# A change to a kernel

A Trainium2 kernel in raw Bass. Each change is traced through the code before it is run; then its result is given, and at the end why.

## The inputs

From the reference program:

~~~python
kernel_name = 'mk_flamingo_gated_d2_seqx_r8_72f58e'
~~~

The reference program's inputs, by name, type and shape:

~~~text
x: float32 [8, 128, 512]
ctx_4096: float32 [8, 128, 512]
mask_SxS2_bk0: bool [128, 128]
g_xattn: float32 [2]
g_ffn: float32 [2]
L0_ffn_lora_A: float32 [8, 16, 512]
L0_ffn_lora_B: float32 [8, 512, 16]
L0_ffn_W: float32 [512, 512]
L0_ffn_bias: float32 [512]
L0_ffn_lora_weights: float32 [8]
L1_xattn_w_q: float32 [512, 512]
L1_xattn_w_k: float32 [128, 512]
L1_xattn_w_v: float32 [128, 512]
L1_xattn_w_out: float32 [512, 512]
L1_ffn_A: float32 [64, 16, 512]
L1_ffn_B: float32 [64, 512, 16]
L1_ffn_Wr: float32 [64, 512]
~~~

## The kernel

This version passes the check below. Parts that the changes do not touch are left out, as marked.

~~~python
from contextlib import ExitStack
import numpy as np
import concourse.bass as bass
from concourse import mybir
F32 = mybir.dt.float32
BF16 = mybir.dt.bfloat16
F32R = mybir.dt.float32r
ALU = mybir.AluOpType
ACT = mybir.ActivationFunctionType
AX = mybir.AxisListType.X
B, S, D = 8, 128, 512
P = 128
C = D // P
PAIRS = B // 2
EPS = 1e-5
DELAYS = 9
TAKEN = -2.0 ** 127
# ... lines 18 to 20 left out
HEADS, GROUPS, DH = 32, 8, 16
HPG = HEADS // GROUPS
PAIRS_G = GROUPS // 2
VW = DH + 1
SLOTS = (0, 1, 0), (0, 0, 1)
TOP_ROW = 3 * 32
STACK = TOP_ROW + 4
EXPERTS, TOPK, RANK = 64, 16, 16
# ... lines 29 to 56 left out
MATS = list(transform_matrices())
def flamingo_kernel(nc, x, ctx_in, mask, mask_t, gates, w_base, lora_a, lora_b, lora_w, bias, wq, wk, wv, wo,
                    moe_a, moe_b, w_router, mats, parity, out):
    with ExitStack() as st:
        def sb(name, shape, dt=F32):
            return st.enter_context(nc.sbuf_tensor(name, shape, dt))
        def sem(name):
            return st.enter_context(nc.semaphore(name))
        def sems(name):
            return [sem(f"{name}{u}") for u in (0, 1)]
        X = sb("X", [P, B, D])
        stats = sb("stats", [P, B, 2])
        rstd = sb("rstd", [P, B])
        ident = sb("ident", [P, P])[:]
        ident_bf = sb("ident_bf", [P, P], BF16)
        mask_u8 = sb("mask_u8", [P, 2, S], mybir.dt.uint8)
        never = sb("never", [P, 2, S], BF16)
        par = sb("par", [P, 4])
        g_in = sb("g_in", [P, 4])
        tg = sb("tg", [P, 4])
        WQ = sb("WQ", [P, 2, C, D], F32R)
        WK = sb("WK", [P, 2, C, P], F32R)
        WV = sb("WV", [P, 2, C, P], F32R)
        WO = sb("WO", [P, 2, C, D], F32R)
        raw = sb("raw", [P, 4 * D])
        zero_eps = sb("zero_eps", [P, 2])
        neg_half = sb("neg_half", [P, 1])
        ctx_s = sb("ctx_s", [P, 2, D])
        xn = sb("xn", [P, 2, D])
# ... lines 86 to 90 left out
        def sb1(name, shape, dt=F32):
            return early.enter_context(nc.sbuf_tensor(name, shape, dt))
        M = sb1("M", [P, len(MATS), S])
        mat = {n: M[:, k, :] for k, n in enumerate(MATS)}
        W0 = sb1("W0", [P, C, D])
        W0p = sb1("W0p", [P, 2, C, D], F32R)
        xT2 = sb1("xT2", [P, 2, 2, C, P], F32R)
        xn2 = sb1("xn2", [P, 2, D])
        LA = sb1("LA", [P, D])
# ... lines 100 to 105 stand in the diff
        spec = [[products[:, u, k, :] for k in range(4)] for u in (0, 1)]
        x_plus_bias = [spectra[:, u, 0, :] for u in (0, 1)]
        less = sb1("less", [P, 2, 2, C, S + FILL])
        expc = sb1("expc", [P, 2, C, S])
        kept = sb1("kept", [P, 2, C, S])
        wts = sb1("wts", [P, 2, C, S])
        wT = sb1("wT", [P, 2, D])
        top9 = sb1("top9", [P, 2, C, DELAYS])
        nxt = sb1("nxt", [P, 2, C, 8])
        ninth = sb1("ninth", [P, 2, C, 8])
        ntop = sb1("ntop", [P, 2, C])
        vals = sb1("vals", [P, 2, C, DELAYS])
        vsum = sb1("vsum", [P, 2, 2, C])
        early.close()
        MA = sb("MA", [P, 2, C, KR], F32R)
        MB = sb("MB", [P, 2, KC, D], F32R)
        WR = sb("WR", [P, 2, C, EXPERTS], F32R)
        cT = sb("cT", [P, C, 2, 2, P], F32R)
        qp = sb("qp", [P, 2, 2, HPG, S], F32R)
        kp = sb("kp", [P, 2, 2, 2, S], F32R)
        kf = sb("kf", [P, 2, 2, S])
        qst = sb("qst", [P, 2, PAIRS_G, D], F32R)
# ... lines 128 to 131 left out
        ET = sb("ET", [P, 4, HPG, S])
# ... lines 133 to 138 left out
        re, rk, G = (ctx_s[:, :, k * EXPERTS:(k + 1) * EXPERTS] for k in (2, 3, 4))
        rt = ctx_s[:, :, 5 * EXPERTS:5 * EXPERTS + 16].rearrange("p u (k e) -> p u k e", k=2)
        rs = ctx_s[:, :, 5 * EXPERTS + 16:5 * EXPERTS + 20]
        q_turn = nc.dram_tensor("q_turn", (P, 2, 2, HPG * S), F32, kind="Internal").ap()
# ... lines 143 to 150 stand in the diff
        bn_done = [sem(f"bn_done{p}") for p in range(4)]
        mv_done = [sem(f"mv_done{p}") for p in range(4)]
        stats_done = [sem(f"stats_done{p}") for p in range(4)]
        rstd_done = [sem(f"rstd_done{p}") for p in range(4)]
        normed = [sem(f"normed{p}") for p in range(4)]
        x_new = [sems(f"x_new{p}_") for p in range(4)]
        a_mm, cyc_mm, cT_mm = sem("a_mm"), sem("cyc_mm"), sems("cT_mm")
        half_mm, cyc_twice, half_twice = sems("half_mm"), sems("cyc_twice"), sems("half_twice")
        cyc_out, half_out = sem("cyc_out"), sem("half_out")
        corr_prod, corr_mm = sem("corr_prod"), sem("corr_mm")
        top8, neg_top, less8, next8, ninth_set = (sem(n) for n in ("top8", "neg_top", "less8", "next8", "ninth_set"))
        less9, kept_mask, vals_sub, vals_exp = (sem(n) for n in ("less9", "kept_mask", "vals_sub", "vals_exp"))
        exp_c, vals_sum, inv_sum, w_built = (sem(n) for n in ("exp_c", "vals_sum", "inv_sum", "w_built"))
        wt_mm, wt_out, we_mm, wo_mm, spec_prod, inv_mm = (sem(n) for n in ("wt_mm", "wt_out", "we_mm", "wo_mm", "spec_prod", "inv_mm"))
        lora_mm, lora_folded, w0_high, w0_low = (sem(n) for n in ("lora_mm", "lora_folded", "w0_high", "w0_low"))
        x_bias = sem("x_bias")
        xT_mm = [sem(f"xT_mm{p}") for p in range(4)]
        xT_high = [sem(f"xT_high{p}") for p in range(4)]
        xT_low = [sem(f"xT_low{p}") for p in range(4)]
        y_mm = sem("y_mm")
        cT_high, cT_low, q_mm, q_high, q_low, k_mm, v_mm, k_set, k_high, k_low, v_set = (
            sem(n) for n in ("cT_high", "cT_low", "q_mm", "q_high", "q_low", "k_mm", "v_mm", "k_set", "k_high", "k_low", "v_set"))
        ones_set = sem("ones_set")
        stacked, maxima_in = sems("stacked"), sems("maxima_in")
        q_away, k_away = sem("q_away"), sem("k_away")
        score_mm, row_max, mT_mm, mT_high, mT_low = (sem(n) for n in ("score_mm", "row_max", "mT_mm", "mT_high", "mT_low"))
        less_mm, probs, av_mm = (sem(n) for n in ("less_mm", "probs", "av_mm"))
        inv_den, att_set, aT_mm, aT_high, aT_low, o_mm = (
            sem(n) for n in ("inv_den", "att_set", "aT_mm", "aT_high", "aT_low", "o_mm"))
        r_mm, h_mm, r_top, r_less, r_top2, r_less2, r_neg, r_exp, r_kept, r_sum, r_inv, gate_set = (
            sem(n) for n in ("r_mm", "h_mm", "r_top", "r_less", "r_top2", "r_less2", "r_neg", "r_exp",
# ... lines 182 to 193 stand in the diff
        MAX_BANKS = 8
        MAX_FIRST = 4
        MAX_STEPS = 0, 1
        MAX_TURN = 3
# ... lines 198 to 214 stand in the diff
                sp.dma_start(B2s[u][1:HALF], B2s[u][HALF + 1:S]).then_inc(cyc_twice[u], 16)
                sp.dma_start(B2s[u][0:1], ctx_in[b, S - 1:S]).then_inc(cyc_twice[u], 16)
                sp.wait_ge(half_out, 2 * b + 2)
                sp.dma_start(C1s[u][HALF:S], C1s[u][0:HALF]).then_inc(half_twice[u], 16)
                sp.dma_start(C2s[u][0:HALF], C2s[u][HALF:S]).then_inc(half_twice[u], 16)
            with sp.Fori(0, PAIRS - 1) as i:
                for u in (0, 1):
                    both_halves(2 * i + u, u)
                    sp.dma_start(ctx_s[:, u, :], ctx_in[2 * i + u + 2]).then_inc(ctx_ld[u], 16)
            for u in (0, 1):
                both_halves(B - 2 + u, u)
# ... lines 226 to 235 stand in the diff
                        after_group(u)
                    for slot, part in enumerate(SLOTS[0]):
                        sp.dma_start(qst[32 * slot:32 * slot + 32, u, :, :].bitcast(F32),
                                     q_turn.rearrange("(r p) w u n -> w u p r n", p=32)[part, u]).then_inc(stacked[u], 16)
                    if u == 0:
                        sp.wait_ge(k_away, 16 * pair + 16)
                    for slot, part in enumerate(SLOTS[1]):
                        sp.dma_start(kst[32 * slot:32 * slot + 32, u, :, :, :].rearrange("p r e n -> p r (e n)").bitcast(F32),
                                     k_turn.rearrange("(r p) w u n -> w u p r n", p=32)[part, u]).then_inc(stacked[u], 16)
            def maxima(i, u):
                sp.wait_ge(mT_low, 2 * i + u + 1)
                for e in (0, 1):
                    for part in (0, 1):
                        row = TOP_ROW + 2 * e + part
                        sp.dma_start(qst[row:row + 1, u, :, :].rearrange("p r (j n) -> p (r j) n", j=HPG).bitcast(F32),
# ... lines 251 to 253 left out
            with sp.Fori(0, PAIRS - 1) as i:
                for u in (0, 1):
                    sp.wait_ge(cT_mm[u], i + 1)
                    sp.dma_start(ctx_s[:, u, :], ctx_in[2 * i + u + 2]).then_inc(ctx_ld[u], 16)
                maxima(i, 1)
                stack(i + 1, lambda u: sp.wait_ge(less_mm, STEPS * i + GROUPS * (u + 1)))
                maxima(i + 1, 0)
            maxima(PAIRS - 1, 1)
            with sp.Fori(0, PAIRS) as i:
                for u in (0, 1):
                    sp.wait_ge(x_new[3][u], i + 2)
                    sp.dma_start(out[2 * i + u], X[:, 2 * i + u, :]).then_inc(stored, 16)
            sp.wait_ge(stored, 16 * B)
        @block.gpsimd
        def _(pool):
# ... lines 269 to 271 left out
            g.memset(neg_half[:], -0.5).then_inc(consts_set, 1)
            g.memset(less[:], STAND_IN).then_inc(consts_set, 1)
            g.memset(ninth[:], STAND_IN).then_inc(consts_set, 1)
            pool.wait_ge(consts_set, 5)
            def inverse_std(p, b, u):
                pool.wait_ge(stats_done[p], b + 1)
                pool.wait_ge(consts_set, 5)
                g.tensor_tensor(rstd[:, bass.ds(b, 1)], stats[:, b, 1:2], neg_half[:], ALU.pow).then_inc(rstd_done[p], 1)
            for b in range(B):
                pool.wait_ge(stats_done[0], b + 1)
                g.tensor_tensor(rstd[:, b:b + 1], stats[:, b, 1:2], neg_half[:], ALU.pow).then_inc(rstd_done[0], 1)
            def split(n):
# ... lines 284 to 290 stand in the diff
                if gate is not None:
                    g.tensor_scalar(w, w, tg[:, gate:gate + 1], factor, ALU.mult, ALU.mult).then_inc(raw_scaled, 1)
                    pool.wait_ge(raw_scaled, scales + 1)
                g.tensor_copy(parts[:, 0], w).then_inc(raw_high, 1)
                pool.wait_ge(raw_high, n + 1)
                g.tensor_tensor(parts[:, 1], w, parts[:, 0].bitcast(F32), ALU.subtract).then_inc(raw_split, 1)
            pool.wait_ge(tanh_done, 1)
            pool.wait_ge(lora_in, 16 * 5)
            g.tensor_scalar(lw[:, 1:2], lw[:, 0:1], tg[:, 1:2], 2.0, ALU.mult, ALU.mult).then_inc(scaled, 1)
            pool.wait_ge(scaled, 1)
# ... lines 301 to 314 stand in the diff
            with pool.Fori(0, PAIRS) as i:
                for u in (0, 1):
                    pool.wait_ge(x_new[1][u], i + 1)
                    pool.wait_ge(consts_set, 5)
                    g.tensor_tensor(x_plus_bias[u], X[:, 2 * i + u, :], BI[:], ALU.add).then_inc(x_bias, 1)
                for u in (0, 1):
# ... lines 321 to 327 stand in the diff
                    inverse_std(3, 2 * i + u, u)
        @block.scalar
# ... lines 330 to 336 stand in the diff
            act.dma_start(W0[:], w_base).then_inc(lora_in, 16)
            act.dma_start(LA[:], lora_a).then_inc(lora_in, 16)
            act.dma_start(LB[:], lora_b).then_inc(lora_in, 16)
# ... lines 340 to 342 left out
            a.activation(tg[:], g_in[:], ACT.Tanh).then_inc(tanh_done, 1)
            def copy(dst, src):
                return a.activation(dst, src, ACT.Copy)
            def spectra_out(b, u, i):
                k = 4 * u
                act.wait_ge(cyc_mm, b + 1)
                copy(B1s[u][0:HALF + 1], bank[0:HALF + 1, k + 3, :]).then_inc(cyc_out, 1)
                copy(B2s[u][HALF:S], bank[HALF:S, k + 3, :]).then_inc(cyc_out, 1)
# ... lines 351 to 356 stand in the diff
                act.wait_ge(less8, C * b + C)
                for c in range(C):
                    a.activation(expc[:, u, c, :], bank[:, k + 0, c * S:(c + 1) * S], ACT.Exp,
# ... lines 360 to 362 left out
            def weights_turned(b, u):
                act.wait_ge(wt_mm, b + 1)
                copy(wT[:, u, :], bank[:, 4 * u + 2, :]).then_inc(wt_out, 1)
# ... lines 366 to 368 left out
            with act.Fori(0, PAIRS - 1) as i:
                for u in (0, 1):
                    b = 2 * i + u
                    weights_turned(b, u)
# ... lines 373 to 385 stand in the diff
                elif item == "c":
                    act.wait_ge(cT_mm[n], pair + 1)
                    copy(cT[:, :, 0, n, :], o.rearrange("p (c n) -> p c n", c=C)).then_inc(cT_high, 1)
                elif item == "q":
                    act.wait_ge(q_mm, 2 * pair + n + 1)
                    for u in (0, 1):
                        copy(qp[:, 0, u, 2 * n:2 * n + 2, :],
                             o.rearrange("p (j u n) -> p j u n", j=2, u=2)[:, :, u, :]).then_inc(q_high, 1)
                elif item == "k":
                    act.wait_ge(k_set, 2 * pair + 2)
# ... lines 396 to 402 stand in the diff
                    turned_high(2 * i + u + 1, 1 - u)
            for b in range(B // 2, B):
                if b + 1 < B:
                    turned_high(b + 1, 1 - b % 2)
                for item in FIRST[b]:
                    ahead_high(0, *item)
            def experts_high(b, u):
                act.wait_ge(xT_mm[3], b + 1)
                copy(xT[:, u, 0, :, :], bank[:, 4 * u, :]).then_inc(xT_high[3], 1)
# ... lines 412 to 418 left out
            def attention(i, ahead):
                for s in range(STEPS):
# ... lines 421 to 423 left out
                    a.activation(ET[:, s % 4, :, :], bank[:, LESS_RING[s % 2], :], ACT.Exp,
# ... lines 425 to 429 left out
                    if s == 12:
                        act.wait_ge(aT_mm, 2 * i + 1)
                        copy(aT[:, 0, 0, :, :], bank[:, SPARE, :]).then_inc(aT_high, 1)
# ... lines 433 to 435 left out
                copy(aT[:, 1, 0, :, :], bank[:, SPARE, :]).then_inc(aT_high, 1)
# ... lines 437 to 443 left out
            attention(PAIRS - 1, False)
            def turned_gated_high(b, u):
                for q in (0, 1):
                    act.wait_ge(hT_mm, 2 * b + q + 1)
                    copy(hT[u][:, 0, 4 * q:4 * q + 4, :], bank[:, 4 * u + q, :]).then_inc(hT_high, 1)
            with act.Fori(0, PAIRS - 1) as i:
# ... lines 450 to 454 left out
            experts_high(B - 1, 1)
            turned_gated_high(B - 2, 0)
            router_exp(B - 1, 1)
            turned_gated_high(B - 1, 1)
        @block.vector
        def _(dve):
# ... lines 461 to 463 left out
            def token_stats(p, b, u):
                settle()
                v.bn_stats(bn[:, u, :], X[:, b, :]).then_inc(bn_done[p], 1)
# ... lines 467 to 470 left out
                v.tensor_tensor(stats[:, b, :], mv[:, u, :], zero_eps[:], ALU.add).then_inc(stats_done[p], 1)
            def low(dst, whole, high):
                return v.tensor_tensor(dst, whole, high.bitcast(F32), ALU.subtract)
            def normalise(p, b, u):
                dve.wait_ge(rstd_done[p], b + 1)
# ... lines 476 to 500 stand in the diff
                settle()
                for c in range(C):
                    v.max(top9[:, u, c, 0:8], corr[:, c, :]).then_inc(top8, 1)
                dve.wait_ge(top8, C * b + C)
                v.tensor_scalar(ntop[:, u, :], top9[:, u, :, 0], -1.0, None, ALU.mult).then_inc(neg_top, 1)
                for c in range(C):
                    v.match_replace(less[:, u, 0, c, 0:S], top9[:, u, c, 0:8], corr[:, c, :], TAKEN).then_inc(less8, 1)
# ... lines 508 to 515 left out
                v.tensor_tensor(vals[:, u, :, :], top9[:, u, :, :],
                                ntop[:, u, :].unsqueeze(2).broadcast_to([P, C, DELAYS]), ALU.add).then_inc(vals_sub, 1)
            def delay_weights(b, u):
                dve.wait_ge(vals_sub, b + 1)
                settle()
                for c in range(C):
                    v.match_replace(less[:, u, 1, c, :], ninth[:, u, c, :], less[:, u, 0, c, :], TAKEN).then_inc(less9, 1)
                dve.wait_ge(less9, C * b + C)
                v.tensor_scalar(kept[:, u, :, :], less[:, u, 1, :, 0:S], TAKEN, None, ALU.is_equal).then_inc(kept_mask, 1)
# ... lines 525 to 531 left out
                for c in range(C):
                    v.scalar_tensor_tensor(wts[:, u, c, :], expc[:, u, c, :], vsum[:, u, 1, c:c + 1],
                                           kept[:, u, c, :], ALU.mult, ALU.mult).then_inc(w_built, 1)
            def delay_products(b, u, i):
                k = 4 * u
                dve.wait_ge(we_mm, b + 1)
                v.tensor_tensor(spec[u][0], bank[:, k + 3, :], B1s[u], ALU.mult).then_inc(spec_prod, 1)
                v.tensor_tensor(spec[u][1], bank[:, k + 3, :], B2s[u], ALU.mult).then_inc(spec_prod, 1)
                dve.wait_ge(wo_mm, b + 1)
                dve.wait_ge(half_twice[u], 32 * i + 32)
                v.tensor_tensor(spec[u][2], bank[:, k + 1, :], C1s[u], ALU.mult).then_inc(spec_prod, 1)
                v.tensor_tensor(spec[u][3], bank[:, k + 1, :], C2s[u], ALU.mult).then_inc(spec_prod, 1)
            def add_delayed(b, u, i):
                dve.wait_ge(inv_mm, b + 1)
                v.scalar_tensor_tensor(X[:, b, :], bank[:, 4 * u, :], tg[:, 0:1], X[:, b, :],
                                       ALU.mult, ALU.add).then_inc(x_new[0][u], 1)
# ... lines 548 to 584 stand in the diff
                elif item == "c":
                    dve.wait_ge(cT_high, 2 * pair + n + 1)
                    low(cT[:, :, 1, n, :], o.rearrange("p (c n) -> p c n", c=C), cT[:, :, 0, n, :]).then_inc(cT_low, 1)
                elif item == "q":
                    dve.wait_ge(q_high, 4 * pair + 2 * n + 2)
                    js = slice(2 * n, 2 * n + 2)
                    for u in (0, 1):
                        last = low(qp[:, 1, u, js, :], o.rearrange("p (j u n) -> p j u n", j=2, u=2)[:, :, u, :],
                                   qp[:, 0, u, js, :])
                    last.then_inc(q_low, 1)
                elif item == "k":
                    dve.wait_ge(k_mm, pair + 1)
                    for e in (0, 1):
                        v.tensor_scalar(kf[:, :, e, :], o[:, 0:2 * S].rearrange("p (u n) -> p u n", u=2), par[:, e:e + 1], None,
                                        ALU.mult).then_inc(k_set, 1)
                    values(pair, 0)
                    dve.wait_ge(k_high, pair + 1)
                    low(kp[:, 1, :, :, :], kf[:], kp[:, 0, :, :, :]).then_inc(k_low, 1)
            def values(pair, u):
# ... lines 604 to 611 stand in the diff
                for e in (0, 1):
                    rows = slice(TOP_ROW, STACK)
                    v.tensor_copy(kst[rows, u, :, e, :],
                                  par[rows, 2 + e:3 + e].unsqueeze(2).broadcast_to([4, PAIRS_G, S])).then_inc(ones_set, 1)
            with dve.Fori(0, PAIRS // 2) as i:
                for u in (0, 1):
                    b = 2 * i + u
                    turned_low(b + 1, 1 - u)
                    normalise(1, b + 2, u)
                    add_feed_forward(b, u, i)
            for u in (0, 1):
                normalise(2, u, u)
            for b in range(B // 2, B):
                if b + 1 < B:
                    turned_low(b + 1, 1 - b % 2)
                if b + 2 < B:
                    normalise(1, b + 2, b % 2)
                add_feed_forward(b, b % 2, b // 2)
                for item in FIRST[b]:
                    ahead_low(0, *item)
            values(0, 1)
            def experts_low(b, u):
                dve.wait_ge(xT_high[3], b + 1)
                low(xT[:, u, 1, :, :], bank[:, 4 * u, :], xT[:, u, 0, :, :]).then_inc(xT_low[3], 1)
            def choose_experts(b, u):
# ... lines 637 to 641 left out
                v.tensor_scalar(rs[:, u, 0:1], rt[:, u, 0, 0:1], -1.0, None, ALU.mult).then_inc(r_neg, 1)
                v.match_replace(rl[:, u, 0, :], rt[:, u, 0, :], s, TAKEN).then_inc(r_less, 1)
# ... lines 644 to 737 left out
            attention(PAIRS - 1, False)
            def turned_gated_low(b, u):
                for q in (0, 1):
                    dve.wait_ge(hT_high, 2 * b + q + 1)
                    low(hT[u][:, 1, 4 * q:4 * q + 4, :], bank[:, 4 * u + q, :], hT[u][:, 0, 4 * q:4 * q + 4, :]).then_inc(hT_low, 1)
            def add_experts(b, u):
                dve.wait_ge(e_mm, b + 1)
                v.tensor_tensor(X[:, b, :], bank[:, 4 * u + 2, :], X[:, b, :], ALU.add).then_inc(x_new[3][u], 1)
            def experts_step(b, u, steps_left=2):
                experts_low(b + 1, 1 - u)
                turned_gated_low(b, u)
                if steps_left > 1:
                    normalise(3, b + 2, u)
# ... lines 751 to 753 left out
            with dve.Fori(0, PAIRS - 1) as i:
                for u in (0, 1):
                    experts_step(2 * i + u, u)
            experts_step(B - 2, 0, steps_left=1)
            turned_gated_low(B - 1, 1)
            add_experts(B - 1, 1)
        @block.tensor
        def _(pe):
            t = nc.tensor
            def mm(o, l, r, start=True, stop=True):
                return t.matmul(o, l, r, start=start, stop=stop)
            def mm3(o, l, r, start=True, stop=True):
                mm(o, l[0], r[0], start, False)
                mm(o, l[0], r[1], False, False)
                return mm(o, l[1], r[0], False, stop)
            def transposes(o, src):
# ... lines 770 to 776 stand in the diff
                if read is not None:
                    pe.wait_ge(spec_prod, read)
                mm(bank[:, k + 3, :], mat["FA"], c_in).then_inc(cyc_mm, 1)
                mm(bank[:, k + 1, :], mat["FL"], c_in).then_inc(half_mm[u], 1)
                pe.wait_ge(normed[0], b + 1)
                mm(bank[:, k + 2, :], mat["FA"], xn[:, u, :]).then_inc(a_mm, 1)
            def correlate(b, u, i):
                pe.wait_ge(x_new[0][u], i + 1)
                pe.wait_ge(corr_prod, 2 * b + 2)
                for c in range(C):
                    cs = slice(c * P, (c + 1) * P)
                    mm(bank[:, 4 * u, cs], spec[u][0][:, cs], mat["G1"], stop=False)
                    last = mm(bank[:, 4 * u, cs], spec[u][1][:, cs], mat["G2"], start=False)
                last.then_inc(corr_mm, 1)
# ... lines 791 to 796 stand in the diff
                pe.wait_ge(cyc_out, 2 * b + 2)
                pe.wait_ge(half_out, 2 * b + 2)
                pe.wait_ge(wt_out, b + 1)
                mm(bank[:, k + 3, :], mat["FA"], wT[:, u, :]).then_inc(we_mm, 1)
                mm(bank[:, k + 1, :], mat["FO"], wT[:, u, :]).then_inc(wo_mm, 1)
            def delayed_sum(b, u):
                for n, name in enumerate(("H1", "H2", "J1", "J2")):
                    pe.wait_ge(spec_prod, 4 * b + n + 1)
                    last = mm(bank[:, 4 * u, :], mat[name], spec[u][n], start=n == 0, stop=n == 3)
                last.then_inc(inv_mm, 1)
            def correlate_step(b, u, i, last_steps=False):
                weight_spectra(b, u)
                correlate(b + 1, 1 - u, i + u)
                if not last_steps:
                    spectra(b + 2, u, i + 1, read=4 * b + 4)
# ... lines 812 to 817 stand in the diff
                    correlate_step(2 * i + u, u, i)
# ... lines 819 to 857 stand in the diff
                            last = mm3(o[:, j * 2 * S:(j + 1) * 2 * S], [WQ[:, w, c, js] for w in (0, 1)],
                                       [xT3[:, c, w, :, :] for w in (0, 1)], c == 0, c == C - 1)
                    last.then_inc(q_mm, 1)
                elif item == "k":
                    pe.wait_ge(cT_low, 2 * pair + 2)
                    values_mm(o, 0)
                    for c in range(C):
                        last = mm3(o[:, 0:2 * S], [WK[:, w, c, :] for w in (0, 1)], [cT[:, c, w, :, :] for w in (0, 1)],
                                   c == 0, c == C - 1)
                    last.then_inc(k_mm, 1)
                elif item == "v":
                    pe.wait_ge(q_low, 2 * pair + 2)
                    values_mm(o, 1)
            def values_mm(o, u):
                for c in range(C):
                    last = mm3(o[:, (2 + u) * S:(3 + u) * S], [cT[:, c, w, u, :] for w in (0, 1)],
                               [WV[:, w, c, :] for w in (0, 1)], c == 0, c == C - 1)
                last.then_inc(v_mm, 1)
            with pe.Fori(0, PAIRS // 2) as i:
                for u in (0, 1):
                    turned(2 * i + u + 1, 1 - u)
                    feed_forward(2 * i + u, u, i)
            pe.wait_ge(raw_split, N_ATTN)
            for b in range(B // 2, B):
                if b + 1 < B:
                    turned(b + 1, 1 - b % 2)
                feed_forward(b, b % 2, b // 2)
                for item in FIRST[b]:
                    ahead_mm(0, *item)
            pe.wait_ge(ready_bf, 2)
            pe.wait_ge(ones_set, 6)
            attn_rows = slice(0, STACK)
            def scores_for_max(i, u, banks):
                b = 2 * i + u
                for n in banks:
# ... lines 893 to 903 left out
                    for jl in (0, 1):
                        j = 2 * half + jl
                        last = mm(o[:, jl * 256:(jl + 1) * 256], qst[0:TOP_ROW, u, r, j * P:(j + 1) * P],
# ... lines 907 to 924 left out
            def attend(i, s):
# ... lines 926 to 929 left out
                for j in range(HPG):
                    at = (g % 4 * HPG + j) * VW
                    last = mm(bank[:, AV_BANK[g // 4], at:at + VW], ET[:, s % 4, j, :], vx[:, u, g, :])
# ... lines 933 to 940 left out
            def output_projection(i, u, chunks=range(C)):
                pe.wait_ge(aT_low, 2 * i + u + 1)
                for c in chunks:
                    last = mm3(bank[:, SPARE, :], [aT[:, u, w, c, :] for w in (0, 1)], [WO[:, w, c, :] for w in (0, 1)],
# ... lines 945 to 950 left out
            def router_mm(b, u):
                pe.wait_ge(xT_low[3], b + 1)
                for c in range(C):
                    last = mm3(bank[:, 4 * u + 1, 0:EXPERTS], [xT[:, u, w, c, :] for w in (0, 1)],
                               [WR[:, w, c, :] for w in (0, 1)], c == 0, c == C - 1)
                last.then_inc(r_mm, 1)
            def experts_in(b, u, i):
                pe.wait_ge(x_new[3][u], i + 1)
                for q in (0, 1):
                    for c in range(C):
                        last = mm3(bank[:, 4 * u + 2 + q, :], [xT[:, u, w, c, :] for w in (0, 1)],
                                   [MA[:, w, c, q * D:(q + 1) * D] for w in (0, 1)], c == 0, c == C - 1)
                    last.then_inc(h_mm, 1)
            def attention(i, ahead):
                scores_for_max(i, 1, range(MAX_FIRST))
                for s in range(STEPS):
# ... lines 967 to 973 left out
                    if ahead and s in AHEAD:
                        ahead_mm(i + 1, *AHEAD[s], after_maxima=2 * i + 1)
# ... lines 976 to 983 left out
                else:
                    turned_input(0, 0)
                turned_attention(i, 1)
# ... lines 987 to 993 stand in the diff
                    scores_for_max(i + 1, 0, (4, 5))
                output_projection(i, 1, range(C // 2, C))
                if ahead:
# ... lines 997 to 1002 left out
            with pe.Fori(0, PAIRS - 1) as i:
                attention(i, True)
            attention(PAIRS - 1, False)
            def turned_gated(b, u):
                hf = hg[u].rearrange("p k r -> p (k r)")
                for q in (0, 1):
                    pe.wait_ge(hg_set, 2 * b + q + 1)
                    transposes(bank[:, 4 * u + q, :], hf[:, q * D:(q + 1) * D]).then_inc(hT_mm, 1)
            def experts_out(b, u):
                for c in range(KC):
                    if c % C == 0:
                        pe.wait_ge(hT_low, 2 * b + c // C + 1)
                    last = mm3(bank[:, 4 * u + 2, :], [hT[u][:, w, c, :] for w in (0, 1)], [MB[:, w, c, :] for w in (0, 1)],
                               c == 0, c == KC - 1)
                last.then_inc(e_mm, 1)
# ... lines 1018 to 1023 left out
            pe.wait_ge(x_new[2][1], PAIRS + 1)
            with pe.Fori(0, PAIRS - 1) as i:
# ... lines 1026 to 1030 left out
def kernel(x, ctx_4096, mask_SxS2_bk0, g_xattn, g_ffn, L0_ffn_lora_A, L0_ffn_lora_B, L0_ffn_W, L0_ffn_bias,
# ... lines 1032 to 1040 left out
    wq = asnp(L1_xattn_w_q).reshape(GROUPS, HPG, DH, D).transpose(1, 0, 2, 3).reshape(D, D).T
# ... lines 1042 to 1068 left out
~~~

## The check

Each version is built for the chip and then run in the instruction-level simulator with its race detector on. The run must end, and the outputs must be finite and agree with the reference within bounds. A version can fail by a data race, a semaphore race, a deadlock, NaN or inf, wrong values, a read of memory that it has not written, or a refusal by the build. The simulator fills memory that was never written with NaN and refuses most reads of bytes that still belong to an earlier tile.

## Change 1, to the kernel above

~~~diff
--- before.py
+++ after.py
@@ -100,6 +100,9 @@
         LB = sb1("LB", [P, D])
         lw = sb1("lw", [P, 2])
         BI = sb1("BI", [P, D])
+        x_spec = sb1("x_spec", [P, 2, D])
+        raw_attn = [sb1(f"raw_attn{n}", [P, C, w])[:] for n, w in enumerate((D, P, P))]
+        raw_attn += [raw.rearrange("p (c n) -> p c n", c=C)]
         spectra = sb1("spectra", [P, 2, 4, D])
         products = sb1("products", [P, 2, 4, D])
         B1s, B2s, C1s, C2s = ([spectra[:, u, k, :] for u in (0, 1)] for k in range(4))
@@ -143,8 +146,10 @@
         k_turn = nc.dram_tensor("k_turn", (P, 2, 2, 2 * S), F32, kind="Internal").ap()
         bank = st.enter_context(nc.psum_tensor("bank", [P, 8, D], F32))
         x_in, ctx_ld = [sem(f"x_in{b}") for b in range(B)], sems("ctx_ld")
+        rest_in = sem("rest_in")
         mats_in, gate_in, mask_in = sem("mats_in"), sem("gate_in"), sem("mask_in")
         lora_in = sem("lora_in")
+        attn_in, attn_high, x_spec_out = sem("attn_in"), sem("attn_high"), sem("x_spec_out")
         raw_in, raw_scaled, raw_high, raw_split = (sem(n) for n in ("raw_in", "raw_scaled", "raw_high", "raw_split"))
         consts_set, tanh_done, scaled = sem("consts_set"), sem("tanh_done"), sem("scaled")
         ready_bf = sem("ready_bf")
@@ -182,12 +187,13 @@
                              "r_kept", "r_sum", "r_inv", "gate_set"))
         hg_set, hT_mm, hT_high, hT_low, e_mm, stored = (
             sem(n) for n in ("hg_set", "hT_mm", "hT_high", "hT_low", "e_mm", "stored"))
-        staged = [(wq, WQ, None, 1.0), (wk, WK, None, 1.0), (wv, WV, None, 1.0), (wo, WO, 2, 1.0)]
-        N_ATTN = len(staged)
-        staged += [(w_router, WR, None, 1.0)]
+        attn_weights = (wq, WQ), (wk, WK), (wv, WV), (wo, WO)
+        N_ATTN = len(attn_weights)
+        staged = [(w_router, WR, None, 1.0)]
         staged += [(moe_a[:, c:c + 2, :], MA[:, :, c:c + 2, :], None, 1.0) for c in range(0, C, 2)]
         staged += [(moe_b[:, c:c + 4, :], MB[:, :, c:c + 4, :], 3, 2.0) for c in range(0, KC, 4)]
-        FIRST = {4: (("c", 0), ("x", 0), ("c", 1)), 5: (("x", 1), ("q", 0)), 6: (("q", 1), ("k", 0)), 7: (("v", 1),)}
+        FIRST = {4: (("c", 0), ("c", 1), ("x", 0), ("x", 1)), 5: (("k", 0), ("q", 0)), 6: (("q", 1),), 7: (("v", 1),)}
+        LORA_BANK = 3, 1, 2, 3
         RING, INPUT_BANK, LESS_RING, AV_BANK, SPARE = (0, 1), 2, (3, 4), (5, 6), 7
         TURNED_MAX = INPUT_BANK, SPARE
         STEPS = 2 * GROUPS
@@ -198,17 +204,25 @@
         AHEAD = {1: ("c", 0), 3: ("x", 0), 4: ("c", 1), 5: ("x", 1), 7: ("q", 0), 9: ("q", 1), 11: ("k", 0), 13: ("v", 1)}
         AHEAD_BANK = {("x", 0): INPUT_BANK, ("x", 1): INPUT_BANK, ("c", 0): INPUT_BANK, ("c", 1): INPUT_BANK,
                       ("q", 0): RING[0], ("q", 1): RING[1], ("k", 0): INPUT_BANK, ("v", 1): RING[1]}
+        FIRST_BANK = {**AHEAD_BANK, ("c", 1): RING[1], ("x", 0): RING[0], ("x", 1): LESS_RING[0]}
+        def input_bank(pair, item, n):
+            first = isinstance(pair, int) and pair == 0
+            return bank[:, (FIRST_BANK if first else AHEAD_BANK)[item, n], :]
         block = st.enter_context(nc.Block())
         @block.sync
         def _(sp):
             for u in (0, 1):
                 for p in range(4):
                     sp.sem_inc(x_new[p][u], 1)
-            sp.dma_start(M[:], mats).then_inc(mats_in, 16)
+            sp.dma_start(M[:, 0:2, :], mats[:, 0:2, :]).then_inc(mats_in, 16)
             for u in (0, 1):
                 sp.dma_start(ctx_s[:, u, :], ctx_in[u]).then_inc(ctx_ld[u], 16)
-            for b in range(B):
+                sp.dma_start(X[:, u, :], x[u]).then_inc(x_in[u], 16)
+            sp.dma_start(M[:, 2:, :], mats[:, 2:, :]).then_inc(rest_in, 16)
+            for b in range(2, B):
                 sp.dma_start(X[:, b, :], x[b]).then_inc(x_in[b], 16)
+            for n, (src, _) in enumerate(attn_weights):
+                sp.dma_start(raw_attn[n], src).then_inc(attn_in, 16)
             def both_halves(b, u):
                 sp.wait_ge(cyc_out, 2 * b + 2)
                 sp.dma_start(B1s[u][HALF + 1:S], B1s[u][1:HALF]).then_inc(cyc_twice[u], 16)
@@ -226,10 +240,10 @@
             for u in (0, 1):
                 sp.dma_start(ctx_s[:, u, :], ctx_in[u]).then_inc(ctx_ld[u], 16)
             def stack(pair, after_group):
+                sp.wait_ge(k_low, pair + 1)
+                sp.dma_start(k_turn, kp[:].rearrange("p w u e n -> p w u (e n)").bitcast(F32)).then_inc(k_away, 16)
                 sp.wait_ge(q_low, 2 * pair + 2)
                 sp.dma_start(q_turn, qp[:].rearrange("p w u j n -> p w u (j n)").bitcast(F32)).then_inc(q_away, 16)
-                sp.wait_ge(k_low, pair + 1)
-                sp.dma_start(k_turn, kp[:].rearrange("p w u e n -> p w u (e n)").bitcast(F32)).then_inc(k_away, 16)
                 sp.wait_ge(q_away, 16 * pair + 16)
                 for u in (0, 1):
                     if after_group:
@@ -284,7 +298,7 @@
                 src, parts, gate, factor = staged[n]
                 w = raw[:, 0:src.shape[1] * src.shape[2]].rearrange("p (c n) -> p c n", c=src.shape[1])
                 if n:
-                    pool.wait_ge(raw_split, n)
+                    pool.wait_ge(raw_split, N_ATTN + n)
                 pool.dma_start(w, src).then_inc(raw_in, 16)
                 scales = sum(x[2] is not None for x in staged[:n])
                 pool.wait_ge(raw_in, 16 * (n + 1))
@@ -301,14 +315,29 @@
             g.tensor_scalar(LB[:], LB[:], lw[:, 1:2], 1.0, ALU.mult, ALU.mult).then_inc(scaled, 1)
             g.tensor_scalar(W0[:], W0[:], tg[:, 1:2], 1.0, ALU.mult, ALU.mult).then_inc(scaled, 1)
             g.tensor_scalar(BI[:], BI[:], tg[:, 1:2], 1.0, ALU.mult, ALU.mult).then_inc(scaled, 1)
-            for n in range(N_ATTN):
-                split(n)
-            with pool.Fori(0, PAIRS) as i:
-                for u in (0, 1):
-                    inverse_std(1, 2 * i + u, u)
+            pool.wait_ge(attn_in, 16 * N_ATTN)
+            g.tensor_scalar(raw_attn[3], raw_attn[3], tg[:, 2:3], 1.0, ALU.mult, ALU.mult).then_inc(scaled, 1)
+            def correlation_products(b, u, i):
+                pool.wait_ge(x_spec_out, b + 1)
+                pool.wait_ge(cyc_twice[u], 48 * i + 48)
+                for n, Bs in enumerate((B1s[u], B2s[u])):
+                    g.tensor_tensor(spec[u][n], x_spec[:, u, :], Bs, ALU.mult).then_inc(corr_prod, 1)
+            for u in (0, 1):
+                correlation_products(u, u, 0)
+            with pool.Fori(0, PAIRS - 1) as i:
+                for u in (0, 1):
+                    b = 2 * i + u
+                    pool.wait_ge(inv_mm, b + 1)
+                    correlation_products(b + 2, u, i + 1)
+                    inverse_std(1, b, u)
+            for n, (_, parts) in enumerate(attn_weights):
+                pool.wait_ge(attn_high, n + 1)
+                g.tensor_tensor(parts[:, 1], raw_attn[n], parts[:, 0].bitcast(F32), ALU.subtract).then_inc(raw_split, 1)
+            inverse_std(1, B - 2, 0)
             for c in range(C):
                 pool.wait_ge(w0_high, c + 1)
                 g.tensor_tensor(W0p[:, 1, c, :], W0[:, c, :], W0p[:, 0, c, :].bitcast(F32), ALU.subtract).then_inc(w0_low, 1)
+            inverse_std(1, B - 1, 1)
             pool.wait_ge(scaled, 4)
             pool.wait_ge(x_new[0][0], PAIRS + 1)
             pool.wait_ge(x_new[0][1], PAIRS + 1)
@@ -321,7 +350,7 @@
                     inverse_std(2, 2 * i + u, u)
             for u in (0, 1):
                 pool.wait_ge(x_new[1][u], PAIRS + 1)
-            for n in range(N_ATTN, len(staged)):
+            for n in range(len(staged)):
                 split(n)
             with pool.Fori(0, PAIRS) as i:
                 for u in (0, 1):
@@ -330,7 +359,7 @@
         def _(act):
             a = nc.scalar
             act.dma_start(g_in[:], gates).then_inc(gate_in, 16)
-            act.dma_start(ident, mats[:, MATS.index("ID"), :]).then_inc(mats_in, 16)
+            act.dma_start(ident, mats[:, MATS.index("ID"), :]).then_inc(rest_in, 16)
             act.dma_start(mask_u8[:, 0, :], mask).then_inc(mask_in, 16)
             act.dma_start(mask_u8[:, 1, :], mask_t).then_inc(mask_in, 16)
             act.dma_start(par[:], parity).then_inc(mask_in, 16)
@@ -351,6 +380,8 @@
                 act.wait_ge(half_mm[u], i + 1)
                 copy(C1s[u][0:HALF], bank[0:HALF, k + 1, :]).then_inc(half_out, 1)
                 copy(C2s[u][HALF:S], bank[HALF:S, k + 1, :]).then_inc(half_out, 1)
+                act.wait_ge(a_mm, b + 1)
+                copy(x_spec[:, u, :], bank[:, k + 2, :]).then_inc(x_spec_out, 1)
             def weights(b, u):
                 k = 4 * u
                 act.wait_ge(neg_top, b + 1)
@@ -373,13 +404,16 @@
                     spectra_out(b + 2, u, i + 1)
                     weights(b + 1, 1 - u)
             weights_turned(B - 2, 0)
+            act.wait_ge(scaled, 5)
+            for n, (_, parts) in enumerate(attn_weights):
+                copy(parts[:, 0], raw_attn[n]).then_inc(attn_high, 1)
             weights(B - 1, 1)
             weights_turned(B - 1, 1)
             for c in range(C):
                 act.wait_ge(lora_folded, c + 1)
                 copy(W0p[:, 0, c, :], W0[:, c, :]).then_inc(w0_high, 1)
             def ahead_high(pair, item, n):
-                o = bank[:, AHEAD_BANK[item, n], :]
+                o = input_bank(pair, item, n)
                 if item == "x":
                     act.wait_ge(xT_mm[2], 2 * pair + n + 1)
                     copy(xT3[:, :, 0, n, :], o.rearrange("p (c n) -> p c n", c=C)).then_inc(xT_high[2], 1)
@@ -396,7 +430,7 @@
                     copy(kp[:, 0, :, :, :], kf[:]).then_inc(k_high, 1)
             def turned_high(b, u):
                 act.wait_ge(xT_mm[1], b + 1)
-                copy(xT2[:, u, 0, :, :], bank[:, 4 + u, :]).then_inc(xT_high[1], 1)
+                copy(xT2[:, u, 0, :, :], bank[:, 6 + u, :]).then_inc(xT_high[1], 1)
             turned_high(0, 0)
             with act.Fori(0, PAIRS // 2) as i:
                 for u in (0, 1):
@@ -476,25 +510,15 @@
                 v.tensor_scalar((xn2 if p == 1 else xn)[:, u, :], X[:, b, :], stats[:, b, 0:1], rstd[:, bass.ds(b, 1)],
                                 ALU.subtract, ALU.mult).then_inc(normed[p], 1)
             dve.wait_ge(consts_set, 5)
-            for b in range(B):
-                if 2 <= b < 4:
-                    normalise(0, b - 2, b - 2)
+            dve.wait_ge(rest_in, 32)
+            dve.wait_ge(mask_in, 48)
+            def first_stats(b):
                 dve.wait_ge(x_in[b], 16)
                 v.bn_stats(bn[:, b % 2, :], X[:, b, :]).then_inc(bn_done[0], 1)
                 dve.wait_ge(bn_done[0], b + 1)
                 v.bn_aggr(mv[:, b % 2, :], bn[:, b % 2, :]).then_inc(mv_done[0], 1)
                 dve.wait_ge(mv_done[0], b + 1)
                 v.tensor_tensor(stats[:, b, :], mv[:, b % 2, :], zero_eps[:], ALU.add).then_inc(stats_done[0], 1)
-            dve.wait_ge(mats_in, 32)
-            v.tensor_copy(ident_bf[:], ident).then_inc(ready_bf, 1)
-            dve.wait_ge(mask_in, 48)
-            v.tensor_scalar(never[:], mask_u8[:], 0.0, TAKEN, ALU.is_equal, ALU.mult).then_inc(ready_bf, 1)
-            def correlation_products(b, u, i):
-                k = 4 * u
-                dve.wait_ge(a_mm, b + 1)
-                dve.wait_ge(cyc_twice[u], 48 * i + 48)
-                v.tensor_tensor(spec[u][0], bank[:, k + 2, :], B1s[u], ALU.mult).then_inc(corr_prod, 1)
-                v.tensor_tensor(spec[u][1], bank[:, k + 2, :], B2s[u], ALU.mult).then_inc(corr_prod, 1)
             def pick_nine(b, u):
                 corr = bank[:, 4 * u, :].rearrange("p (c s) -> p c s", c=C)
                 dve.wait_ge(corr_mm, b + 1)
@@ -548,37 +572,50 @@
                 dve.wait_ge(x_new[0][u], i + 2)
                 token_stats(1, b, u)
             def correlate_step(b, u, i, last_steps=False):
-                correlation_products(b + 1, 1 - u, i + u)
                 if not last_steps:
                     normalise(0, b + 2, u)
                 delay_products(b, u, i)
                 pick_nine(b + 1, 1 - u)
                 delay_weights(b + 1, 1 - u)
                 add_delayed(b, u, i)
-            correlation_products(0, 0, 0)
+            for b in (0, 1):
+                first_stats(b)
+            for u in (0, 1):
+                normalise(0, u, u)
+            for b in range(2, B - 2):
+                first_stats(b)
             pick_nine(0, 0)
+            for b in range(B - 2, B):
+                first_stats(b)
             delay_weights(0, 0)
             with dve.Fori(0, PAIRS - 1) as i:
                 for u in (0, 1):
                     correlate_step(2 * i + u, u, i)
             correlate_step(B - 2, 0, PAIRS - 1, last_steps=True)
+            def fold(c):
+                dve.wait_ge(scaled, 3)
+                dve.wait_ge(lora_mm, c + 1)
+                v.tensor_tensor(W0[:, c, :], bank[:, LORA_BANK[c], :], W0[:, c, :], ALU.add).then_inc(lora_folded, 1)
+            for c in range(C - 1):
+                fold(c)
             delay_products(B - 1, 1, PAIRS - 1)
-            dve.wait_ge(scaled, 3)
-            for c in range(C):
-                dve.wait_ge(lora_mm, c + 1)
-                v.tensor_tensor(W0[:, c, :], bank[:, c, :], W0[:, c, :], ALU.add).then_inc(lora_folded, 1)
+            fold(C - 1)
+            for u in (0, 1):
+                normalise(1, u, u)
             add_delayed(B - 1, 1, PAIRS - 1)
+            v.tensor_copy(ident_bf[:], ident).then_inc(ready_bf, 1)
+            v.tensor_scalar(never[:], mask_u8[:], 0.0, TAKEN, ALU.is_equal, ALU.mult).then_inc(ready_bf, 1)
             def turned_low(b, u):
                 dve.wait_ge(xT_high[1], b + 1)
-                low(xT2[:, u, 1, :, :], bank[:, 4 + u, :], xT2[:, u, 0, :, :]).then_inc(xT_low[1], 1)
+                low(xT2[:, u, 1, :, :], bank[:, 6 + u, :], xT2[:, u, 0, :, :]).then_inc(xT_low[1], 1)
             def add_feed_forward(b, u, i):
                 dve.wait_ge(x_bias, b + 1)
                 dve.wait_ge(y_mm, b + 1)
-                v.tensor_tensor(X[:, b, :], bank[:, 6 + u, :], x_plus_bias[u], ALU.add).then_inc(x_new[1][u], 1)
+                v.tensor_tensor(X[:, b, :], bank[:, 4 + u, :], x_plus_bias[u], ALU.add).then_inc(x_new[1][u], 1)
                 dve.wait_ge(x_new[1][u], i + 2)
                 token_stats(2, b, u)
             def ahead_low(pair, item, n):
-                o = bank[:, AHEAD_BANK[item, n], :]
+                o = input_bank(pair, item, n)
                 if item == "x":
                     dve.wait_ge(xT_high[2], 2 * pair + n + 1)
                     low(xT3[:, :, 1, n, :], o.rearrange("p (c n) -> p c n", c=C), xT3[:, :, 0, n, :]).then_inc(xT_low[2], 1)
@@ -604,8 +641,6 @@
                 dve.wait_ge(v_mm, 2 * pair + u + 1)
                 v.tensor_copy(vx[:, u, :, 0:DH], bank[:, AHEAD_BANK["kv"[u], u], (2 + u) * S:(3 + u) * S]
                               .rearrange("p (g w) -> p g w", w=DH)).then_inc(v_set, 1)
-            for u in (0, 1):
-                normalise(1, u, u)
             turned_low(0, 0)
             for u in (0, 1):
                 v.memset(vx[:, u, :, DH:VW], 1.0).then_inc(ones_set, 1)
@@ -770,7 +805,7 @@
                 for c in range(C):
                     last = t.transpose(o[:, c * P:(c + 1) * P], src[:, c * P:(c + 1) * P], ident)
                 return last
-            pe.wait_ge(mats_in, 32)
+            pe.wait_ge(mats_in, 16)
             def spectra(b, u, i, read=None):
                 k, c_in = 4 * u, ctx_s[:, u, :]
                 pe.wait_ge(ctx_ld[u], 16 * i + 16)
@@ -791,6 +826,7 @@
             def weight_spectra(b, u):
                 k = 4 * u
                 pe.wait_ge(w_built, C * b + C)
+                pe.wait_ge(x_spec_out, b + 1)
                 for c in range(C):
                     last = t.transpose(bank[:, k + 2, c * P:(c + 1) * P], wts[:, u, c, :], ident)
                 last.then_inc(wt_mm, 1)
@@ -812,6 +848,7 @@
                 delayed_sum(b, u)
             for u in (0, 1):
                 spectra(u, u, 0)
+            pe.wait_ge(rest_in, 32)
             correlate(0, 0, 0)
             with pe.Fori(0, PAIRS - 1) as i:
                 for u in (0, 1):
@@ -819,39 +856,45 @@
             correlate_step(B - 2, 0, PAIRS - 1, last_steps=True)
             pe.wait_ge(lora_in, 16 * 5)
             pe.wait_ge(scaled, 3)
-            pe.wait_ge(x_new[0][0], PAIRS + 1)
-            for c in range(C):
-                mm(bank[:, c, :], LA[:, c * P:(c + 1) * P], LB[:]).then_inc(lora_mm, 1)
+            def low_rank(c):
+                mm(bank[:, LORA_BANK[c], :], LA[:, c * P:(c + 1) * P], LB[:]).then_inc(lora_mm, 1)
+            for c in range(C - 1):
+                low_rank(c)
             weight_spectra(B - 1, 1)
+            pe.wait_ge(lora_folded, 1)
+            low_rank(C - 1)
             delayed_sum(B - 1, 1)
             def turned(b, u):
                 pe.wait_ge(normed[1], b + 1)
-                transposes(bank[:, 4 + u, :], xn2[:, u, :]).then_inc(xT_mm[1], 1)
+                transposes(bank[:, 6 + u, :], xn2[:, u, :]).then_inc(xT_mm[1], 1)
             def feed_forward(b, u, i):
                 pe.wait_ge(x_new[1][u], i + 1)
                 pe.wait_ge(xT_low[1], b + 1)
                 for c in range(C):
-                    last = mm3(bank[:, 6 + u, :], [xT2[:, u, w, c, :] for w in (0, 1)],
+                    last = mm3(bank[:, 4 + u, :], [xT2[:, u, w, c, :] for w in (0, 1)],
                                [W0p[:, w, c, :] for w in (0, 1)], c == 0, c == C - 1)
                 last.then_inc(y_mm, 1)
+            turned(0, 0)
             pe.wait_ge(x_new[0][1], PAIRS + 1)
-            turned(0, 0)
             pe.wait_ge(w0_low, C)
             def ahead_mm(pair, item, n, after_maxima=None):
-                o = bank[:, AHEAD_BANK[item, n], :]
+                o = input_bank(pair, item, n)
                 if item == "x":
                     pe.wait_ge(normed[2], 2 * pair + n + 1)
-                    pe.wait_ge(cT_low, 2 * pair + n + 1)
+                    if after_maxima is not None:
+                        pe.wait_ge(cT_low, 2 * pair + n + 1)
                     transposes(o, xn[:, n, :]).then_inc(xT_mm[2], 1)
                 elif item == "c":
                     pe.wait_ge(ctx_ld[n], 16 * pair + 16 * PAIRS + 16)
-                    if n == 1:
+                    if after_maxima is not None and n == 1:
                         pe.wait_ge(xT_low[2], 2 * pair + 1)
                     elif after_maxima is not None:
                         pe.wait_ge(mT_low, after_maxima)
                     transposes(o, ctx_s[:, n, :]).then_inc(cT_mm[n], 1)
                 elif item == "q":
                     pe.wait_ge(xT_low[2], 2 * pair + 2)
+                    if n == 1:
+                        pe.wait_ge(cT_low, 2 * pair + 2)
                     for j in (0, 1):
                         js = slice((2 * n + j) * P, (2 * n + j + 1) * P)
                         for c in range(C):
@@ -987,7 +1030,7 @@
                 if ahead:
                     scores_for_max(i + 1, 0, (2, 3))
                 else:
-                    pe.wait_ge(raw_split, len(staged))
+                    pe.wait_ge(raw_split, N_ATTN + len(staged))
                     router_mm(0, 0)
                 output_projection(i, 1, range(C // 2))
                 if ahead:
~~~

### Trace

1. Hunks in order.
   - Early SBUF: adds `x_spec`, `raw_attn` (three tiles plus a view of `raw`).
   - Semaphores: adds `rest_in`, `attn_in`, `attn_high`, `x_spec_out`.
   - Tables: `staged` loses the attention weights; `FIRST` is reordered; `LORA_BANK`, `FIRST_BANK`, `input_bank` are new.
   - sync: M load split (`mats_in` 16, `rest_in` 16), x loads reordered, attention weights loaded; `stack` stores `k_turn` first.
   - gpsimd: `raw_split` offset; scale of `raw_attn[3]`; `correlation_products` moved here; low parts and `inverse_std(1, ...)` interleaved.
   - scalar: ident on `rest_in`; copy to `x_spec`; high parts; `turned_high` bank 6+u.
   - vector: `first_stats` split around `pick_nine(0, 0)`; products removed; `fold`; banks swapped; `normalise(1, ...)` moved; `ready_bf` work moved.
   - tensor: waits on `mats_in` 16 and `rest_in` 32, `x_spec_out` wait, LoRA banks, FF banks, waits in `ahead_mm`, final `raw_split` wait.

2. Space and first writers. `x_spec` is 2·512·4 = 4096 B; `raw_attn` adds 8192 + 2048 + 2048 = 12288 B, all in the early region. Its total is not fully printed, so no sum is formed. `raw_attn[3]` is `raw` as [P, 4, 512], written by sync's DMA, scaled by Pool after `attn_in` 64, and copied by ACT after `scaled` 5. The first `split(0)` reloads `raw` on the Pool queue after `raw_split` ≥ N_ATTN + n only when `n` is nonzero. Is n = 0 safe? Pool first passes `x_new[1][u]` ≥ 5, which follows FF and so `w0_low`, issued after the low parts. PE also waits `raw_split, N_ATTN` before b = 4, whose FF feeds `x_new[1]`. The reads of `raw` are complete.

3. Matrices. PE starts after `mats_in` 16 with FA and FL from M[:, 0:2]. The body of `transform_matrices` is left out, so their positions are not visible. The other matrices and ident are used after `rest_in` 32, which two DMAs of 16 make.

4. `x_spec` and PSUM bank k+2. `act.wait_ge(a_mm, b + 1)` precedes the copy, and the transposes in `weight_spectra` wait `x_spec_out, b + 1` before overwriting the bank. Does Pool ever touch PSUM? Its operands are `x_spec`, `B1s`, `B2s` and `spec`, all SBUF, as the Trainium skill's PSUM page requires of GpSimd.

5. Removed DVE waits: `a_mm` and `cyc_twice`. Can `normalise(0, b + 2, u)` overwrite xn[u] under the matmul of b? DVE has already passed `corr_mm` ≥ b+1 in `pick_nine(b)`. That needs `corr_prod` 2b+2, then `x_spec_out` b+1, then `a_mm` b+1. Closed for b = 0, 3 and 5. The same chain gives `cyc_twice` before `delay_products` reads B1s.

6. Reuse of spec[u][0:2]. Pool's write for b+2 waits `inv_mm` b+1, after PE read all four products of b. DVE's write in `delay_products(b)` comes after `corr_mm` b+1. For the next ACT write of `x_spec[u]`, PE's `spectra(b+2)` waits `spec_prod` 4b+4, which lies behind that same `corr_mm`. These are ordered.

7. Start-up, run by hand, since the producer of `corr_prod` changed engine. DVE now does:
   - `first_stats(0)`, `first_stats(1)`: `stats_done[0]` = 2.
   - `normalise(0, 0, 0)`, `normalise(0, 1, 1)`: need `rstd_done[0]` 1 and 2.
   - `for b in range(2, B - 2): first_stats(b)`, b = 2, 3, 4, 5: `stats_done[0]` = 6.
   - `pick_nine(0, 0)`: `dve.wait_ge(corr_mm, b + 1)`, so `corr_mm` ≥ 1.
   - only then `for b in range(B - 2, B): first_stats(b)`, giving 7 and 8.

8. Who raises `corr_mm`? PE's `correlate(0, 0, 0)` does, after `pe.wait_ge(corr_prod, 2 * b + 2)`, i.e. 2. After the diff `corr_prod` is raised only in Pool's `correlation_products`. Where is that on Pool? Its unchanged prefix has `for b in range(B): pool.wait_ge(stats_done[0], b + 1)` followed by the `pow` for each b. The trips b = 0 to 5 pass with counts 1 to 6. Trip b = 6 needs `stats_done[0]` ≥ 7.

9. Could something else supply the seventh count? `stats_done[0]` is raised in `first_stats`; `token_stats(p, ...)` appears with p = 1 and 2 in the printed lines, raising other semaphores. The sync prologue's `sem_inc` touches only `x_new`. Could Pool reach the products another way? They are printed after the `pow` loop, the tanh scaling and the `attn_in` wait, and Pool's instruction stream takes its waits in order. DVE equally cannot pass its wait to issue `first_stats(6)`. The old order had all eight stats ahead of the first product and of `pick_nine(0)`. The loop is closed: Pool (`stats_done[0]` 7) → DVE (`corr_mm` 1) → PE (`corr_prod` 2) → Pool.

10. Remaining places. LoRA: banks 3, 1, 2 are free after `delayed_sum(B-2)`, bank 3 is reused after `lora_folded` 1, and `weight_spectra(B-1, 1)` uses 5 to 7. `turned(0, 0)` writes bank 6 after its `wt_out`; FF bank 4 comes after `x_new[0][1]`. FIRST: c0 bank 2, c1 bank 1, x0 bank 0, x1 bank 3; k in bank 2 waits `cT_low` 2, q0 in bank 0 waits `xT_low` 2, q1 in bank 1 waits `cT_low` 2, v in bank 1 waits `q_low` 2. `stack` taking k first matches the new order of `FIRST`, and the later rounds produce both anyway. No second fault appears.

11. Weighing. The cycle in steps 7 to 9 uses printed waits alone, depends on no timing and is met before the first correlation is read. No race was found ahead of it. The forecast is that the run stops with Pool at count 7, DVE at `corr_mm` 1 and PE at `corr_prod` 2, and never ends.

Verdict before the run: it deadlocks (chance of passing: 3 in 100).

### Result

The version deadlocked.

~~~text
DeadlockException: Deadlock detected!
simulate(): machine quiescent with 51 timeline(s) still parked — deadlock:
  core 0 I-1015: parked on SemWait { wait: SyncWait { sync_type: semaphore, id: 167, ant_name: Some("corr_mm"), wait_mode: sem_ge_imm, wait_value: Some(1), wait_reg: None }, receive_overhead_ns: 7 }
  core 0 I-2122: parked on SemWait { wait: SyncWait { sync_type: semaphore, id: 166, ant_name: Some("corr_prod"), wait_mode: sem_ge_imm, wait_value: Some(2), wait_reg: None }, receive_overhead_ns: 29 }
[cut]
~~~

## Trying a fix

Steps 7 to 9 found it. The parked `corr_mm` 1 is DVE's wait in `pick_nine(0, 0)`; `corr_prod` 2 is PE's in `correlate(0, 0, 0)`. The message is cut before Pool's wait. Pool's last two `pow` trips must follow the first products, which keeps DVE's new order.

~~~diff
--- before.py
+++ after.py
@@ -292,5 +292,5 @@
                 pool.wait_ge(consts_set, 5)
                 g.tensor_tensor(rstd[:, bass.ds(b, 1)], stats[:, b, 1:2], neg_half[:], ALU.pow).then_inc(rstd_done[p], 1)
-            for b in range(B):
+            for b in range(B - 2):
                 pool.wait_ge(stats_done[0], b + 1)
                 g.tensor_tensor(rstd[:, b:b + 1], stats[:, b, 1:2], neg_half[:], ALU.pow).then_inc(rstd_done[0], 1)
@@ -325,4 +325,6 @@
             for u in (0, 1):
                 correlation_products(u, u, 0)
+            for b in range(B - 2, B):
+                inverse_std(0, b, b % 2)
             with pool.Fori(0, PAIRS - 1) as i:
                 for u in (0, 1):
~~~

Pool now needs only `stats_done[0]` 6 before the first products, so `corr_mm` reaches 1 and DVE issues the last two statistics. Pool then raises `rstd_done[0]` to 7 and 8, in the old order, before `normalise(0, 6, 0)` needs 7. No space is added. The remaining risk is a fault hidden behind the early deadlock, likely in the overlaid SBUF or the matrix order, which are partly left out. Chance of passing: 85 in 100.

The patched version failed with a data race.

~~~text
RaceCondition: Single-core race (core 0)
WRITE(cT) without proper synchronization with prior op WRITE(spectra) which is Pool instruction #65, but this WRITE is only synchronized with Pool instructions through #60.
Prior Instruction I-443 :  PL TensorTensor out=[dt.float32@spectra_set+2048:[[4096, 128], [1, 512]]] in=[dt.float32@X_set:R[Pool_tmp_450][[4096, 128], [1, 512]], dt.float32@BI_set:[[512, 128], [1, 512]]] op=AluOpType.add  update:S[x_bias]++1
Current Instruction I-712 : ACT Activation wait:S[cT_mm0]>=1 out=[dt.float32r@cT_set:[[2048, 128], [512, 4], [1, 128]]] in=[dt.float32@bank_set+1024:[[4096, 128], [1, 512]], 0, 1, 0] func=ActivationFunctionType.Copy  update:S[cT_high]++1
~~~

### A second try, on top of the first

The first deadlock is gone and a hidden fault shows. Pool's add writes `x_plus_bias[1]`, `spectra` from element 2048; ACT's copy writes `cT` on the same bytes. Change 1 puts `x_spec` (4096 B) and `raw_attn` (12288 B) before `spectra`, moving it 16384 B into the bytes later given to `cT`, likely out of those of `MB`. `cT` is filled from b = 4, while adds for b = 5 and 7 still use that row, so a wait alone cannot cure it. A repair must restore `spectra`'s place. Allocating it first does so; `x_spec` and `raw_attn` may then share bytes with `cT`, since their last reads precede PE's `raw_split` N_ATTN wait. Row `x_plus_bias[0]` has the same lifetime and returns too.

~~~diff
--- before.py
+++ after.py
@@ -101,8 +101,8 @@
         lw = sb1("lw", [P, 2])
         BI = sb1("BI", [P, D])
+        spectra = sb1("spectra", [P, 2, 4, D])
         x_spec = sb1("x_spec", [P, 2, D])
         raw_attn = [sb1(f"raw_attn{n}", [P, C, w])[:] for n, w in enumerate((D, P, P))]
         raw_attn += [raw.rearrange("p (c n) -> p c n", c=C)]
-        spectra = sb1("spectra", [P, 2, 4, D])
         products = sb1("products", [P, 2, 4, D])
         B1s, B2s, C1s, C2s = ([spectra[:, u, k, :] for u in (0, 1)] for k in range(4))
~~~

`spectra` returns to its offset in the passing kernel, so its rows should again be overwritten only after the feed-forward. The tensors moved behind it are finished before PE's `raw_split` wait, which precedes every write of `cT`. `products` and all later tensors stay where the last run had them, and the space total is unchanged. What remains is a third fault later in the run, such as the swapped banks, which no run has yet reached. Chance of passing: 85 in 100.

The patched version passed the check.

The pass bears out both repairs together; hunk 1 of the second try was not run alone, and nothing ran on a chip. They cure both faults. "must follow the first products" is too strong: trips 6 and 7 need only follow product 0, and issuing all statistics first would also do. Those trips now also stand behind `attn_in` and product 1. "A repair must restore `spectra`'s place" is too strong as well: any placement would do in which the rows of `x_plus_bias`, and the inserted and shifted tensors too, share no byte with a tensor whose writes are not ordered after their last use. The second try was also wrong that no run had reached the swapped banks: the copy that raced stands on ACT behind `turned_high(5, 1)`, which reads bank 7. That `spectra` left the bytes of `MB` was a guess at left-out lines.

## Why change 1 failed

The first rule comes from the code: each of three waits needs an increment that can be issued only after that wait itself has passed. In the passing kernel DVE issued all eight statistics before any product and made the products itself, so Pool's loop closed no cycle. The Trainium skill's page on debugging hangs names unsatisfiable waits as a cause, so a chip would hang too. A chip run was not run.

The second rule: tensors that share addresses across `early.close()` must have disjoint, ordered lifetimes. Inserting early tensors moves every early tensor after them, and with it the pairs that share bytes. Before the change `x_plus_bias` lay 16384 B lower, likely under `MB`, which Pool's `split` fills only after `x_new[1][u]` reaches PAIRS + 1, when DVE has read every row. The first `cT` copies have no such wait, and on PE the transposes that feed them stand ahead of the feed-forward of b = 5 to 7.

The trace in hindsight. The forecast of a deadlock was right, and steps 7 to 9 decided it: `stats_done[0]` stops at 6 against 7, `corr_mm` at 0 against 1, `corr_prod` at 0 against 2.

Step 10 was wrong to say "No second fault appears". With the deadlock cured, the run met a data race between `spectra` and `cT`. Step 2 counted the added bytes but did not test which early tensors they moved, nor which tiles allocated after `early.close()` then shared their addresses. The left-out lines hid the exact offsets, yet the shift of 16384 B was printed and called for that question.

Step 3 rested on the left-out order of `transform_matrices`. The patched version passes with the same split matrix load, so that load holds in the simulator.

To carry over. When a producer moves to another engine's queue, or an engine that feeds the waits ahead of it is reordered, follow every wait ahead of the producer on its queue and check that the increments which that wait needs do not lie behind a wait on the product. When tensors are inserted into a region that is reused later, check the lifetimes of the inserted tensors, and of all the tensors that they shift, against the tensors that later take their bytes.
